# A change to a kernel

A Trainium2 kernel in raw Bass. Each change is traced through the code before it is run; then its result is given, and at the end why.

## The inputs

From the reference program:

~~~python
kernel_name = 'mk_conv_seq_d2_conv_nhwc768_r4_295d19'
~~~

The reference program's inputs, by name, type and shape:

~~~text
x: float32 [1, 48, 48, 192]
L0_conv_qkv_w: float32 [192, 576]
L0_conv_qkv_b: float32 [576]
L0_conv_proj_w: float32 [192, 192]
L0_conv_proj_b: float32 [192]
L0_conv_rel_pos_h: float32 [95, 16]
L0_conv_rel_pos_w: float32 [95, 16]
L0_conv_ln1_g: float32 [192]
L0_conv_ln1_b: float32 [192]
L0_conv_ln2_g: float32 [192]
L0_conv_ln2_b: float32 [192]
L0_conv_mlp_w1: float32 [192, 768]
L0_conv_mlp_b1: float32 [768]
L0_conv_mlp_w2: float32 [768, 192]
L0_conv_mlp_b2: float32 [192]
L1_conv_g1: float32 [192]
L1_conv_be1: float32 [192]
L1_conv_g2: float32 [192]
L1_conv_be2: float32 [192]
L1_conv_w1: float32 [8, 24, 24, 2]
L1_conv_b1: float32 [8, 24, 2]
L1_conv_w2: float32 [8, 24, 24, 2]
L1_conv_b2: float32 [8, 24, 2]
L1_conv_fc1_w: float32 [192, 768]
L1_conv_fc1_b: float32 [768]
L1_conv_fc2_w: float32 [768, 192]
L1_conv_fc2_b: float32 [192]
~~~

## The kernel

This version passes the check below. Parts that the changes do not touch are left out, as marked.

~~~python
from contextlib import ExitStack
import concourse.bass as bass
from concourse import mybir
F32 = mybir.dt.float32
F16 = mybir.dt.float16
ALU = mybir.AluOpType
ACT = mybir.ActivationFunctionType
AX = mybir.AxisListType.X
ds = bass.ds
S = 48
N = S * S
C = 192
# ... lines 13 to 16 left out
T = 96
NT = N // T
CT = 4
NC = NT // CT
CW = CT * T
HID = 4 * C
HM = HID // 128
KT = N // 128
QW = 2 * CW
NQ = N // QW
# ... lines 27 to 46 left out
WS = 256.0
# ... lines 48 to 50 left out
def wait_used(eng, sem, count):
    if not (isinstance(count, int) and count <= 0):
        eng.wait_ge(sem, count)
def norm_chunk(dve, nc, src, stats, mv, rstd, dst, sem, n, dst_free, beside_root=lambda: None):
    dve.nop(nofuse=True)
    for t in range(CT):
        ins = nc.vector.bn_stats(stats[:, t, :], src[:, t, :])
# ... lines 58 to 60 left out
    for t in range(CT):
        ins = nc.vector.bn_aggr(mv[:, t, :], stats[:, t, :])
    ins.then_inc(sem["mean"], 1)
    dve.wait_ge(sem["mean"], n + 1)
    nc.vector.tensor_scalar(rstd[:, 0, :], mv[:, :, 1], EPS, None, ALU.add).then_inc(sem["var"], 1)
# ... lines 66 to 68 left out
    for t in range(CT):
        ins = nc.vector.tensor_scalar(dst[:, t, :], src[:, t, :], mv[:, t, 0:1], rstd[:, 1, t:t + 1],
                                      ALU.subtract, ALU.mult)
    ins.then_inc(sem["out"], 1)
def norm_root(pool, nc, rstd, sem, n):
    pool.wait_ge(sem["var"], n + 1)
    nc.gpsimd.tensor_tensor(rstd[:, 1, :], rstd[:, 0, :], rstd[:, 2, :], ALU.pow).then_inc(sem["rstd"], 1)
def build(nc, d, out):
    ctx = ExitStack()
    with ctx:
        def sb(name, shape, dt=F32, where=ctx):
            return where.enter_context(nc.sbuf_tensor(name, shape, dt))
        def sem(name):
            return ctx.enter_context(nc.semaphore(name))
        def norm_sems(name):
            return {k: sem(f"{name}_{k}") for k in ("stats", "mean", "var", "rstd", "out")}
        kq_d = nc.dram_tensor("kq_d", (2, 2, C, N), F16).ap()
        qw_d = nc.dram_tensor("qw_d", (2, C, N), F16).ap()
# ... lines 87 to 92 stand in the diff
        attn = sb("attn", [T, NT, C])
        v_all = sb("v_all", [128, NH, KT, HD])
        w_qkv = sb("w_qkv", [C2 + 1, 2, 3 * C])
        w_proj = sb("w_proj", [C2 + 1, 2, C])
        w_up = [sb("w_up0", [C2, 2, 2, HID], F16)]
        w_dn = [sb("w_dn0", [128, 2, HM, C], F16)]
# ... lines 99 to 105 stand in the diff
        dft_w = sb("dft_w", [T, 4 * KF])
        idft_w = sb("idft_w", [4 * KF, T])
        dft_h = sb("dft_h", [2 * S, 2, 2 * S])
        f_w = sb("f_w", [C2, 2, 2, 2, C2])
        f_wn = sb("f_wn", [C2, 2, C2])
        f_b1 = sb("f_b1", [C2, 2, 2])
        f_b2 = sb("f_b2", [2 * S, C])
        with ExitStack() as r:
            qc0, kc0 = (sb(n, [128, N], F16, r) for n in ("qc0", "kc0"))
        xin = sb("xin", [T, CT, C])
        xh2 = [sb(f"xh{i}", [T, CT, C]) for i in range(2)]
        stats = sb("stats", [T, CT, 6])
        mv = sb("mv", [T, CT, 2])
        rstd = sb("rstd", [T, 3, CT])
        khlw = sb("khlw", [C2, 2, 2, 2, CW], F16)
        mx_p = sb("mx_p", [128, KT, MP])
        mx = sb("mx", [128, KT])
        mneg = sb("mneg", [GT, 128], F16)
        rden = sb("rden", [T, 2 * CT])
        half_of = sb("half_of", [2 * S, 2])
        with ExitStack() as r:
            rel = [sb(f"rel{i}", [2 * S, S, S], F32, r) for i in range(2)]
            rel_hi = [sb(f"rel_hi{i}", [2 * S, S, S], F16, r) for i in range(2)]
            xnt = [sb(f"xnt{i}", [C2 + 1, 2, CW], F32, r) for i in range(2)]
            xnk = [sb(f"xnk{i}", [C2 + 1, 2, CW], F32, r) for i in range(2)]
            xin2 = [xin, sb("xin1", [T, CT, C], F32, r)]
        with ExitStack() as r:
            stage = [[sb(f"stage_{part}{i}", [2 * S, H3, N], F16, r) for part in ("hi", "lo")] for i in range(2)]
        with ExitStack() as r:
            x1 = sb("x1", [T, NT, C], F32, r)
            xnt_all = sb("xnt_all", [C2, NC, 2, 2, CW], F16, r)
            r3 = sb("r3", [T, NT, C], F32, r)
        ka = sb("ka", [128, 2, N], F16)
# ... lines 139 to 145 stand in the diff
        with ExitStack() as r:
            v_ext = sb("v_ext", [128, 2, KT, 32], F32, r)
            prob = sb("prob", [128, 4, QW], F32, r)
            o_sb = sb("o_sb", [128, 2, CW], F32, r)
            w_up_f = [sb(f"w_up_f{i}", [C2, 2, HID], F32, r) for i in range(2)]
            w_dn_f = [sb(f"w_dn_f{i}", [128, HM, C], F32, r) for i in range(2)]
        with ExitStack() as r:
            hid_f = sb("hid_f", [128, HM, CW], F32, r)
        f_x = sb("f_x", [C2, 2, KG, 2, S])
        f_a = sb("f_a", [C2, 2, KG, 2, S])
        f_r = sb("f_r", [C2, 2, KG, 2, S])
        f_y = sb("f_y", [2 * S, KG, C])
        f_c = sb("f_c", [2 * S, KG, C])
        f_o = sb("f_o", [2 * S, KG, C])
        f_u = sb("f_u", [2 * S, KG, C])
        h1 = sb("h1", [T, CT, C])
        hid = sb("hid", [128, HM, 2, CW], F16)
        u_sb = sb("u_sb", [4 * KF, CT, C])
        w_up.append(sb("w_up1", [C2, 2, 2, HID], F16))
        w_dn.append(sb("w_dn1", [128, 2, HM, C], F16))
        xnt_f = sb("xnt_f", [C2, 2, CW])
        y_sb = sb("y_sb", [T, CT, C])
        f_in = sb("f_in", [2 * S, 2, KG, C])
        at_t = sb("at_t", [C2 + 1, 2, CW])
        ps = ctx.enter_context(nc.psum_tensor("ps", [128, 8, 512], F32))
# ... lines 171 to 203 left out
        op_ps = sem("op_ps")
        op_hi = sem("op_hi")
        op_lo = sem("op_lo")
# ... lines 207 to 235 left out
        up0 = {k: sem(f"mlp0_{k}") for k in ("up_ps", "act", "hi", "lo", "dn_ps", "sum")}
        up1 = {k: sem(f"mlp1_{k}") for k in ("up_ps", "act", "hi", "lo", "dn_ps", "sum")}
        ln3 = norm_sems("ln3")
        h1_mul = sem("h1_mul")
        h1_ok = sem("h1_ok")
        r3_ok = sem("r3_ok")
        fw_ps = sem("fw_ps")
        u_ok = sem("u_ok")
        u_out = sem("u_out")
        f_in_ok = [sem("f_in0"), sem("f_in1")]
        fh_ps = sem("fh_ps")
        fx_ok = sem("fx_ok")
        f1_ps = sem("f1_ps")
        fa_ok = sem("fa_ok")
        fr_ok = sem("fr_ok")
        f2_ps = sem("f2_ps")
        fy_ok = sem("fy_ok")
        fc_ok = sem("fc_ok")
        fo_ok = sem("fo_ok")
        fi_ps = sem("fi_ps")
        fu_ok = sem("fu_ok")
        fu_out = sem("fu_out")
        u2_in = sem("u2_in")
# ... lines 259 to 264 stand in the diff
        y_out = sem("y_out")
        block = ctx.enter_context(nc.Block())
        x_t = d["x"].rearrange("(t p) c -> p t c", p=T)
        out_t = out.rearrange("(t p) c -> p t c", p=T)
        NCONST = [0]
        FIRST = 16 * 5
        def load(eng, dst, src):
            eng.dma_start(dst, src, allow_slow_non_contiguous=True).then_inc(consts, 16)
            NCONST[0] += 16
        def load_weights(eng):
            load(eng, w_proj[C2:C2 + 1, 1, :], d["L0_conv_proj_b"].rearrange("(o c) -> o c", o=1))
            load(eng, w_proj[0:C2, :, :], d["L0_conv_proj_w"].rearrange("(k p) n -> p k n", p=C2))
            for i, bu in enumerate(("L0_conv_mlp_b1", "L1_conv_fc1_b")):
                load(eng, b_up[i][:, :], d[bu].rearrange("(m p) -> p m", p=128))
            load(eng, gain[1][:, :], d["L0_conv_ln2_g"].rearrange("(k p) -> p k", p=C2))
            load(eng, shift[1][:, :], d["L0_conv_ln2_b"].rearrange("(k p) -> p k", p=C2))
# ... lines 281 to 287 stand in the diff
            load(eng, dft_h[:, :, :], d["c_dft_h"])
            load(eng, f_b1[:, :, :].rearrange("p r k -> p (r k)"), d["f_b1"].rearrange("r (k p) -> p (r k)", p=C2))
            for r in range(2):
                load(eng, f_b2[r * S:(r + 1) * S, :], d["f_b2"][r:r + 1, :].to_broadcast([S, C]))
        def load_filters(eng, layer):
            eng.wait_ge(fw_zero, 1)
            for b in range(NB):
                p0 = (b % 4) * BS
                load(eng, f_w[p0:p0 + BS, layer, b // 4, :, p0:p0 + BS],
                     d["f_w"][layer, :, b].rearrange("r k o -> k r o"))
        def wait_consts(eng):
            eng.wait_ge(consts, ALL_CONSTS)
        ALL_CONSTS = 16 * (2 + 4 + 2 + 4 + 3 + 1 + 2 + 2 * NB)
        assert GU * 6 == 2 * GS * 5
        GROUP_K = LEAD % 5 + 5
        STORES = (16 * 4, 16 * 2)
        def units(first, last):
# ... lines 305 to 316 left out
        def chunk_of(x, c):
            return x[:, ds(c, 1), :, :, :].rearrange("p o k l t -> p (o k) l t")
# ... lines 319 to 324 left out
        before = [("max", 0, k) for k in range(GU)] + [("max", 1, k) for k in range(LEAD)]
# ... lines 326 to 342 left out
        assert U_HEAD % RING == 0 and MW * (MP - 1) < N <= MW * MP <= 512 * MP
# ... lines 344 to 354 left out
        def _(sp):
            def load_x(c):
                wait_used(sp, ln1["out"], c - 1)
                sp.dma_start(xin2[c % 2][:, :, :], x_t[:, c * CT:(c + 1) * CT, :]).then_inc(x_in[c % 2], 16)
            def load_q96(k, c2):
                cols = slice(2 * c2 * CW, 2 * (c2 + 1) * CW)
                for r, part in enumerate((0, 1, 0)):
                    src = (kq_d[1, part], qw_d[part])[k][:, cols].rearrange("(x m) t -> m x t", m=2 * HD)
# ... lines 363 to 374 left out
            def load_table(i):
                table = (d["c_rel_h"], d["c_rel_w"])[i]
                sp.dma_start(rel[i][:, :, :].rearrange("p x y -> p (x y)"),
                             table[0:HD].rearrange("c x y -> c (x y)").unsqueeze(0)
                             .to_broadcast([6, HD, S * S])).then_inc(rel_in[i], 16)
# ... lines 380 to 387 left out
            sp.dma_start(mask[:, :], d["c_mask"][0:2 * HD, :].unsqueeze(0).to_broadcast([3, 2 * HD, 3]))\
              .then_inc(mask_in, 16)
            for c in range(NC):
# ... lines 391 to 395 left out
                for i in (2, 3, 0, 1):
                    dst = kq_d[i // 2, :, (i % 2) * C2:(i % 2 + 1) * C2, c * CW:(c + 1) * CW]
# ... lines 398 to 402 left out
                for i in range(2):
                    dst = qw_d[:, i * C2:(i + 1) * C2, c * CW:(c + 1) * CW]
# ... lines 405 to 410 left out
            def load_c(n, p, step=None):
                parts = [(qc[p][0:HD, :], kq_d[1, 0:1, ds(n * HD, HD), :]),
                         (kc[p][0:HD, :], kq_d[0, 0:1, ds(n * HD, HD), :])]
                for ab in range(2):
                    parts.append((qc[p][HD + ab * S:HD + (ab + 1) * S, :], rel_d[ab, ds(n, 1), :, 0, :]))
# ... lines 416 to 419 left out
            def load_k(n, p, step=None):
                for r, part in enumerate((0, 0, 1)):
                    if step is not None:
                        sp.wait_ge(s_ps, step + r)
                    sp.dma_start(ka[r * HD:(r + 1) * HD, p, :],
                                 kq_d[0, part:part + 1, ds(n * HD, HD), :].rearrange("o p t -> (o p) t"))\
                      .then_inc(k_in[p], 16)
            def load_qv(n, q, b, step=None):
                def rows(ab, i):
                    return rel_d[ab, ds(n, 1), i * R3:(i + 1) * R3, :, q * QW:(q + 1) * QW]\
                        .rearrange("o r h t -> (r h) o t").to_broadcast([2 * R3, 3, QW])
                v3 = qv[:, b, :, :].rearrange("p (i j) t -> p i j t", j=3)
                parts = [(qv[r * HD:(r + 1) * HD, b, :, :],
                          kq_d[1, part:part + 1, ds(n * HD, HD), q * QW:(q + 1) * QW]
                          .rearrange("o p t -> p o t").to_broadcast([HD, NV, QW]))
                         for r, part in enumerate((0, 1, 0))]
                for i in range(3):
                    r = 3 * HD
                    parts.append((v3[r:r + 2 * R3, i, :, :], rows(0, i)))
                    r += 2 * R3
                    parts.append((v3[r:r + 2 * R3, :, i, :], rows(1, i)))
# ... lines 441 to 444 left out
            def m_through_dram(n, p, q, count):
# ... lines 446 to 449 left out
                sp.dma_start(qv[QR:QR + 1, b, :, :],
                             m_d[b:b + 1, :].unsqueeze(1).to_broadcast([1, NV, QW])).then_inc(qv_in[b], 16)
# ... lines 452 to 488 left out
            for half in range(2):
                sp.wait_ge(op_lo, (half + 1) * OT // 2)
                store_rel(0, slice(half * N // 2, (half + 1) * N // 2))
            sp.wait_ge(op_lo, 2 * OT)
            store_rel(1, slice(0, N))
            sp.wait_ge(op_lo, 2 * OT + OT // 2)
            store_rel(2, slice(0, N // 2))
# ... lines 496 to 501 left out
            store_rel(2, slice(N // 2, N))
# ... lines 503 to 507 left out
            store_rel(3, slice(0, N))
# ... lines 509 to 513 left out
            def load_mlp(i, step):
                up, dn = (("L0_conv_mlp_w1", "L0_conv_mlp_w2"), ("L1_conv_fc1_w", "L1_conv_fc2_w"))[i]
                sp.wait_ge(s_ps, step)
                sp.dma_start(w_up_f[i][:, :, :], d[up].rearrange("(k p) n -> p k n", p=C2)).then_inc(w_mlp_in, 16)
# ... lines 518 to 526 left out
            def load_xr(c):
                wait_used(sp, x1_ok, c)
                sp.dma_start(xin[:, :, :], x_t[:, ds(c * CT, CT), :]).then_inc(xr_in, 16)
            u1_t = u1_d.rearrange("(t a) r k c -> (a r k) t c", a=2)
            u2_t = u2_d.rearrange("(t a) r k c -> (a r k) t c", a=2)
            def store_u1(c):
                sp.wait_ge(u_ok, c + 1)
                sp.dma_start(u1_t[:, ds(c * CT, CT), :], u_sb[:, :, :]).then_inc(u_out, 16)
            def block0(c, more):
                if more:
# ... lines 537 to 543 left out
            def f_load(g):
                for r in range(2):
                    sp.dma_start(f_in[r * S:(r + 1) * S, g % 2, :, :],
                                 u1_d[:, r, ds(g * KG, KG), :]).then_inc(f_in_ok[g % 2], 16)
            def f_store(g):
                sp.wait_ge(fu_ok, g + 1)
                for r in range(2):
                    sp.dma_start(u2_d[:, r, ds(g * KG, KG), :],
                                 f_u[r * S:(r + 1) * S, :, :]).then_inc(fu_out, 16)
            f_load(0)
            f_load(1)
            for g in range(G):
                if g + 2 < G:
                    sp.wait_ge(fh_ps, g + 1)
                    f_load(g + 2)
                f_store(g)
            sp.wait_ge(fu_out, 32 * G)
            def load_u2(c):
                wait_used(sp, iw_ps, c)
# ... lines 563 to 575 stand in the diff
        @block.gpsimd
        def _(pool):
            nc.gpsimd.memset(rstd[:, 2, :], -0.5).then_inc(exponent, 1)
            pool.wait_ge(exponent, 1)
            for i in range(2):
                nc.gpsimd.memset(xnk[i][C2:C2 + 1, :, :], 1.0)
                ins = nc.gpsimd.memset(xnt[i][C2:C2 + 1, :, :], 1.0)
            ins.then_inc(ones_row, 1)
            pool.wait_ge(ones_row, 1)
            nc.gpsimd.memset(f_w[:, :, :, :, :], 0.0).then_inc(fw_zero, 1)
            def columns_first(c):
                wait_used(pool, kqw_out[c % 2], 32 * (c // 2))
                for i in range(2):
                    pool.wait_ge(kq_lo, 4 * c + 3 + i)
                    nc.gpsimd.tensor_copy(khlw[:, c % 2, i, :, :].rearrange("p l (w h) -> p l w h", w=S),
                                          khl[:, c % 2, 2 + i, :, :].rearrange("p l (h w) -> p l w h", w=S))\
                      .then_inc(qw_ok, 1)
# ... lines 593 to 599 left out
            nc.gpsimd.tensor_scalar(half_of[:, 0:1], mask[:, 0:1], -1.0, 1.0, ALU.mult, ALU.add).then_inc(halves, 1)
# ... lines 601 to 611 left out
            def copy_v(n, p):
                nc.gpsimd.tensor_copy(v_ext[:, p, :, 0:HD],
                                      v_all[:, ds(n, 1), :, :].rearrange("p o j c -> p (o j) c")).then_inc(v_in, 1)
# ... lines 615 to 617 left out
            for w in w_up_f + w_dn_f:
                nc.gpsimd.tensor_scalar(w[:, :, :], w[:, :, :], WS, None, ALU.mult).then_inc(w_scaled, 1)
            pool.wait_ge(w_scaled, 4)
            for i in range(2):
                for f, hi in ((w_up_f[i], w_up[i][:, :, 0, :]), (w_dn_f[i], w_dn[i][:, 0, :, :])):
                    nc.gpsimd.tensor_copy(hi, f[:, :, :]).then_inc(w_hi, 1)
            pool.wait_ge(w_hi, 4)
            for i in range(2):
                for f, hi, lo in ((w_up_f[i], w_up[i][:, :, 0, :], w_up[i][:, :, 1, :]),
                                  (w_dn_f[i], w_dn[i][:, 0, :, :], w_dn[i][:, 1, :, :])):
                    nc.gpsimd.tensor_tensor(lo, f[:, :, :], hi, ALU.subtract).then_inc(w_pair, 1)
            for i in range(1, NH // 2):
                for p in range(2):
                    pool.wait_ge(pv_ps, (2 * i + p - 1) * PAIRS)
                    copy_v(2 * i + p, p)
            wait_consts(pool)
            def lo_of_hidden(c, sems, tiles=range(HM)):
                for m in tiles:
                    pool.wait_ge(sems["hi"], c * HM + m + 1)
                    nc.gpsimd.tensor_tensor(hid[:, m, 1, :], hid_f[:, m, :], hid[:, m, 0, :],
                                            ALU.subtract).then_inc(sems["lo"], 1)
# ... lines 639 to 645 stand in the diff
                if more:
                    norm_root(pool, nc, rstd, ln2, c + 1)
                    bias_into(c + 1, 0, ln2, x1b_ok)
                if not is_at(c, 0):
                    skip(c - 1)
                norm_root(pool, nc, rstd, ln3, c)
            def skip(c):
                pool.wait_ge(h1_ok, c + 1)
                nc.gpsimd.tensor_tensor(r3[:, ds(c * CT, CT), :], h1[:, :, :], y_sb[:, :, :],
                                        ALU.add).then_inc(r3_ok, 1)
            norm_root(pool, nc, rstd, ln2, 0)
# ... lines 657 to 669 stand in the diff
            act.wait_ge(exponent, 1)
            nc.scalar.activation(f_wn[:, 0, 0:CT], rstd[:, 2, :], ACT.Copy)
            act.wait_ge(first_in, FIRST)
            nc.scalar.activation(w_qkv[0:C2, :, C:2 * C], w_qkv[0:C2, :, C:2 * C], ACT.Copy, scale=SCALE)
            nc.scalar.activation(w_qkv[C2:C2 + 1, 1, C:2 * C], w_qkv[C2:C2 + 1, 1, C:2 * C], ACT.Copy,
                                 scale=SCALE).then_inc(wk_ok, 1)
            def in_key_order(x):
                return x.rearrange("p (j a b) -> p a j b", j=3, b=R3)
            def gain_bias(c):
                act.wait_ge(t1_ps, c + 1)
                wait_used(act, v_ps, c - 1)
                for k in range(2):
                    nc.scalar.activation(xnt[c % 2][0:C2, k, :], ps[0:C2, k, 0:CW], ACT.Identity,
                                         bias=shift[0][:, k:k + 1], scale=gain[0][:, k:k + 1])
                    nc.scalar.activation(in_key_order(xnk[c % 2][0:C2, k, :]),
                                         ps[0:C2, k, 0:CW].rearrange("p (a j b) -> p a j b", j=3, b=R3),
# ... lines 686 to 696 left out
            for c in range(NC):
# ... lines 698 to 706 left out
                for i in range(4):
                    act.wait_ge(kq_ps, 4 * c + i + 1)
                    nc.scalar.activation(khl[:, c % 2, i, 0, :], ps[0:C2, 2 + i, 0:CW], ACT.Copy).then_inc(kq_hi, 1)
# ... lines 710 to 718 left out
            def attn_transposed(c, bank=4):
                act.wait_ge(at_ps, c + 1)
                wait_used(act, pr_ps, c)
                nc.scalar.activation(at_t[0:C2, :, :], ps[0:C2, bank:bank + 2, 0:CW], ACT.Copy).then_inc(att_ok, 1)
            def norm_transposed(c, i, ps_sem, done, bank=4):
                act.wait_ge(ps_sem, c + 1)
                wait_used(act, x_lo, c + i * NC)
                for k in range(2):
                    nc.scalar.activation(xnt_f[:, k, :], ps[0:C2, bank + k, 0:CW], ACT.Identity,
# ... lines 728 to 731 left out
            def period(n, p):
                for s in range(STEPS):
# ... lines 734 to 736 left out
                    nc.scalar.activation(prob[:, s4(p, s), :].rearrange("p (a b) -> p a b", a=2),
                                         ps[:, 3 + 2 * (s % 2):5 + 2 * (s % 2), 0:CW],
# ... lines 739 to 748 left out
            def out_group(n, p, q):
# ... lines 750 to 757 left out
                nc.scalar.activation(o_sb[:, par, :], ps[:, 7, 0:CW], ACT.Copy).then_inc(o_ok, 1)
# ... lines 759 to 768 left out
            def gelus(c, i, sems, between):
                wait_used(act, sems["lo"], c * HM)
                def hi(m):
                    act.wait_ge(sems["act"], c * HM + m + 1)
                    nc.scalar.activation(hid[:, m, 0, :], hid_f[:, m, :], ACT.Copy).then_inc(sems["hi"], 1)
                for m in range(HM):
# ... lines 775 to 777 left out
                    nc.scalar.activation(hid_f[:, m, :], ps[:, m % 2, 0:CW], ACT.Gelu,
                                         bias=b_up[i][:, m:m + 1], scale=1 / WS).then_inc(sems["act"], 1)
                    if m == 1:
                        wait_used(act, sems["dn_ps"], c)
# ... lines 782 to 789 left out
            def block0(c, more):
                gelus(c, 0, up0, lambda: attn_transposed(c + 1) if more else None)
                if more:
# ... lines 793 to 824 left out
            def block1(c, more):
                gelus(c, 1, up1, lambda: None)
                if more:
# ... lines 828 to 831 left out
        def _(pe):
            def mm(o, l, r, start=True, stop=True):
                return nc.tensor.matmul(o, l, r, start=start, stop=stop)
# ... lines 835 to 839 left out
            def stay_awake(count, bank, x):
                for _ in range(count):
                    mm(ps[:, bank, 0:CW], x[:, 0:128], x[:, 0:CW])
            def transposes(src, bank):
                for k in range(2):
                    for t in range(CT):
# ... lines 846 to 856 left out
            for c in range(NC):
# ... lines 858 to 860 left out
                for i in range(4):
# ... lines 862 to 864 left out
                    mm(ps[0:C2, 2 + i, 0:CW], w_qkv[0:C2, 0, col:col + C2], xn[0:C2, 0, :], stop=False)
                    mm(ps[0:C2, 2 + i, 0:CW], w_qkv[:, 1, col:col + C2], xn[:, 1, :],
# ... lines 867 to 869 left out
                for j in range(3):
                    o = ps[:, 6 + j // 2, (j % 2) * C:(j % 2 + 1) * C]
                    mm(o, xk[0:C2, 0, j * 128:(j + 1) * 128], w_qkv[0:C2, 0, 2 * C:3 * C], stop=False)
                    ins = mm(o, xk[:, 1, j * 128:(j + 1) * 128], w_qkv[:, 1, 2 * C:3 * C], start=False)
# ... lines 874 to 877 left out
            def op_tile(s, i):
# ... lines 879 to 881 left out
                for j in range(OR):
# ... lines 883 to 889 left out
                    ins = mm(o, stat[s % 2][:, r, :], x)
# ... lines 891 to 900 left out
            def ring_unit(n, p, unit, count, slot):
# ... lines 902 to 911 left out
                if kind == "max":
                    qt, w = q * GT + k // MP, k % MP * MW
                    end = min(w + MW, N)
# ... lines 915 to 920 left out
                else:
                    pe.wait_ge(o_ok, n * NQ + group + 1)
                    for t in range(CT):
# ... lines 924 to 929 left out
            def attn_transposed(c, bank=4):
# ... lines 931 to 933 left out
                transposes(attn[:, c * CT:(c + 1) * CT, :], bank).then_inc(at_ps, 1)
            def project(c, bank=6):
                pe.wait_ge(att_ok, c + 1)
                for t in range(CT):
                    for k in range(2):
                        ins = mm(ps[0:T, bank + t // 2, (t % 2) * C:(t % 2 + 1) * C],
# ... lines 940 to 951 left out
            def scores(n, p, s, j):
# ... lines 953 to 958 left out
                ins = mm_quarters(3 + 2 * (s % 2) + j, CW, ka[0:QR + 1, p, k0:k0 + 128],
                                  qv[0:QR + 1, (p + q) % 2, v, j * CW:(j + 1) * CW])
                if j == 1:
                    ins.then_inc(s_ps, 1)
            def values(n, p, s):
# ... lines 964 to 967 left out
                for e in range(2):
                    for j in range(2):
                        r = 32 * (2 * e + j)
                        ins = nc.tensor.matmul(ps[r:r + 32, 7, 0:CW], v_ext[:, p, (s + e) % GS, :],
                                               prob[:, s4(p, s + e), j * CW:(j + 1) * CW],
# ... lines 973 to 1018 left out
            def up(c, i, sems, before_tile):
                x = chunk_of(xnt_all, c)
                def hi_products(m):
                    wait_used(pe, sems["act"], c * HM + m - 1 if m > 1 or not is_at(c, 0) else 0)
                    for k in range(2):
                        for part in range(2):
                            mm(ps[:, m % 2, 0:CW], w_up[i][:, k, part, m * 128:(m + 1) * 128], x[:, k, 0, :],
                               start=(k == 0 and part == 0), stop=False)
                def lo_products(m):
                    for k in range(2):
                        ins = mm(ps[:, m % 2, 0:CW], w_up[i][:, k, 0, m * 128:(m + 1) * 128], x[:, k, 1, :],
                                 start=False, stop=(k == 1))
                    ins.then_inc(sems["up_ps"], 1)
                pe.wait_ge(x_hi, i * NC + c + 1)
                hi_products(0)
                hi_products(1)
                pe.wait_ge(x_lo, i * NC + c + 1)
                lo_products(0)
                lo_products(1)
                for m in range(2, HM):
                    if m in before_tile:
                        before_tile[m]()
# ... lines 1041 to 1058 stand in the diff
                    for t in (0, 2):
                        hi_products(t, tiles)
                pe.wait_ge(sems["lo"], (c + 1) * HM)
# ... lines 1062 to 1068 stand in the diff
            def dft(c):
                pe.wait_ge(h1_ok, c + 1)
                for j in range(2):
                    ins = mm(ps[0:4 * KF, 6 + j, 0:2 * C], dft_w[:, :],
                             h1[:, 2 * j:2 * j + 2, :].rearrange("p t c -> p (t c)"))
                ins.then_inc(fw_ps, 1)
            def block0(c, more):
                def project_next():
                    if is_at(c, 0):
                        ring_unit(NH - 1, 1, ("out", NQ - 1, 0), U_ALL - 1, FREE_BANK)
                    wait_used(pe, u_ok, c - 1)
                    project(c + 1)
                up(c, 0, up0, {2: lambda: attn_transposed(c + 1), 4: project_next} if more else {})
                if is_at(c, 0):
                    pe.wait_ge(unit_ok, U_ALL)
                down(c, 0, up0, lambda: norm_transposed(c + 1, ln2, t2_ps) if more else None)
                if c > 0:
                    if more:
# ... lines 1087 to 1093 left out
            stay_awake(34, 4, hid[:, 0, 0, :])
            dft(NC - 1)
            stay_awake(44, 4, hid[:, 0, 0, :])
            def transform(g):
                pe.wait_ge(f_in_ok[g % 2], 32 * (g // 2 + 1))
                wait_used(pe, fx_ok, g)
                for k in range(2):
                    for f in range(KG):
                        ins = mm(ps[0:C2, k, f * 2 * S:(f + 1) * 2 * S], f_in[:, g % 2, f, k * C2:(k + 1) * C2],
                                 dft_h[:, 0, :])
                ins.then_inc(fh_ps, 1)
            def layer1(g):
                pe.wait_ge(fx_ok, g + 1)
                wait_used(pe, fa_ok, g)
                for k in range(2):
                    for r in range(2):
                        o = ps[0:C2, 2 + k, r * KG * S:(r + 1) * KG * S].rearrange("p (k h) -> p k h", h=S)
                        w_r, w_i = f_w[:, 0, k, 0, :], f_w[:, 0, k, 1, :]
                        mm(o, w_r, f_x[:, k, :, r, :], stop=False)
                        ins = mm(o, f_wn[:, k, :] if r == 0 else w_i, f_x[:, k, :, 1 - r, :], start=False)
                ins.then_inc(f1_ps, 1)
            def layer2(g):
                pe.wait_ge(fr_ok, g + 1)
                wait_used(pe, fu_ok, g)
                for f in range(KG):
                    for k in range(2):
                        o = ps[0:2 * S, 4 + f // 2, (f % 2) * C + k * C2:(f % 2) * C + (k + 1) * C2]
                        mm(o, f_a[:, k, f, :, :].rearrange("p r h -> p (r h)"), f_w[:, 1, k, 0, :], stop=False)
                        ins = mm(o, f_r[:, k, f, :, :].rearrange("p r h -> p (r h)"), f_w[:, 1, k, 1, :],
                                 start=False)
                ins.then_inc(f2_ps, 1)
            def inverse(g):
                pe.wait_ge(fo_ok, g + 1)
                for j in range(-(-KG // 2)):
                    w = min(2, KG - 2 * j)
                    ins = mm(ps[0:2 * S, 4 + j, 0:w * C], dft_h[:, 1, :],
# ... lines 1130 to 1132 left out
            pe.wait_ge(up0["sum"], NC)
            pe.wait_ge(u_ok, NC)
            transform(0)
            for g in range(G):
                layer1(g)
                if g > 0:
                    inverse(g - 1)
                if g + 1 < G:
                    transform(g + 1)
                layer2(g)
            stay_awake(14, 3, hid[:, 0, 0, :])
            inverse(G - 1)
            stay_awake(42, 3, hid[:, 0, 0, :])
            def inverse_w(c):
                pe.wait_ge(u2_in, 16 * (c + 1))
                wait_used(pe, x3_ok, c)
                for j in range(2):
                    ins = mm(ps[0:T, 6 + j, 0:2 * C], idft_w[:, :],
# ... lines 1151 to 1157 stand in the diff
            stay_awake(30, 3, hid[:, 0, 0, :])
            norm_transposed(0, ln4, t4_ps)
            stay_awake(8, 3, hid[:, 0, 0, :])
            chunks(block1)
        @block.vector
        def _(dve):
            def norm1(c):
                dve.wait_ge(x_in[c % 2], 16 * (c // 2 + 1))
                norm_chunk(dve, nc, xin2[c % 2], stats, mv, rstd, xh2[c % 2], ln1, c,
                           lambda: wait_used(dve, t1_ps, c - 1))
            norm1(0)
            norm1(1)
            def table_parts(i):
                dve.wait_ge(rel_h16, i + 1)
                dve.wait_ge(halves, 1)
                nc.vector.scalar_tensor_tensor(out=rel_hi[i][:, :, :], in0=rel_hi[i][:, :, :],
                                               scalar=mask[:, 2:3], in1=rel[i][:, :, :],
                                               op0=ALU.mult, op1=ALU.add).then_inc(rel_pair, 1)
            for c in range(NC):
# ... lines 1177 to 1180 left out
                for i in range(4):
                    dve.wait_ge(kq_hi, 4 * c + i + 1)
                    lo, hi, x = khl[:, c % 2, i, 1, :], khl[:, c % 2, i, 0, :], ps[0:C2, 2 + i, 0:CW]
                    nc.vector.tensor_tensor(lo, x, hi, ALU.subtract).then_inc(kq_lo, 1)
                dve.wait_ge(v_ps, c + 1)
                for j in range(3):
                    nc.vector.tensor_copy(v_all[:, :, ds(c * 3 + j, 1), :].rearrange("p n o c -> p n (o c)"),
# ... lines 1188 to 1204 left out
            def projected(c, bank=6, beside_root=lambda: None):
                dve.wait_ge(pr_ps, c + 1)
                dve.wait_ge(xr_in, 16 * (c + 1))
                x1_c = x1[:, ds(c * CT, CT), :]
                nc.vector.tensor_tensor(x1_c.rearrange("p (a b) c -> p a (b c)", a=2), ps[0:T, bank:bank + 2, 0:2 * C],
                                        xin[:, :, :].rearrange("p (a b) c -> p a (b c)", a=2),
                                        ALU.add).then_inc(x1_ok, 1)
                dve.wait_ge(x1_ok, c + 1)
                norm_chunk(dve, nc, x1_c, stats, mv, rstd, xh2[0], ln2, c,
                           lambda: wait_used(dve, t2_ps, c), beside_root)
            def ring_unit(n, p, unit, count, slot):
# ... lines 1216 to 1218 left out
                if kind == "max":
                    if k == 0:
                        wait_used(dve, mx_red, 0 if is_at(n, 0) and group < NQ else n * NQ + group - 2)
                    nc.vector.tensor_reduce(mx_p[:, q * GT + k // MP, k % MP:k % MP + 1], ps[:, slot, 0:min(MW, N - k % MP * MW)], AX,
# ... lines 1223 to 1227 left out
                elif kind == "mt":
                    if not (is_at(n, 0) and group == 0):
                        dve.wait_ge(m_out, 16 * (n * NQ + group))
                    nc.vector.tensor_scalar(mneg[:, :], ps[0:GT, slot, 0:128], -1.0, None,
                                            ALU.mult).then_inc(unit_ok, 1)
                else:
                    o = ps[0:T, slot, 0:2 * CT * (HD + 1)].rearrange("p (t h c) -> p h t c", h=2, c=HD + 1)
# ... lines 1235 to 1239 left out
                    a = attn[:, 2 * CT * q:2 * CT * (q + 1), ds(head * HD, HD)]
                    nc.vector.tensor_tensor(a.rearrange("p (h t) c -> p h t c", h=2), o[:, :, :, 0:HD],
                                            r.unsqueeze(3).to_broadcast([T, 2, CT, HD]),
                                            ALU.mult).then_inc(unit_ok, 1)
# ... lines 1244 to 1260 left out
            def mlp_sum(c, sems, res_ok, free):
                dve.wait_ge(sems["dn_ps"], c + 1)
                dve.wait_ge(res_ok, c + 1)
                free()
                nc.vector.scalar_tensor_tensor(out=y_sb[:, :, :].rearrange("p (a b) c -> p a (b c)", a=2),
                                               in0=ps[0:T, 2:4, 0:2 * C], scalar=1 / WS,
                                               in1=x1[:, ds(c * CT, CT), :].rearrange("p (a b) c -> p a (b c)", a=2),
                                               op0=ALU.mult, op1=ALU.add).then_inc(sems["sum"], 1)
            def lo_of_hidden(c, sems, tiles):
                for m in tiles:
                    dve.wait_ge(sems["hi"], c * HM + m + 1)
                    nc.vector.tensor_tensor(hid[:, m, 1, :], hid_f[:, m, :], hid[:, m, 0, :],
                                            ALU.subtract).then_inc(sems["lo"], 1)
            def block0(c, more):
                tiles = range(POOL_TILES, HM)
                if more:
                    projected(c + 1, 6, lambda: lo_of_hidden(c, up0, tiles))
                    lo_of_input(c + 1, 0)
                else:
                    lo_of_hidden(c, up0, tiles)
                mlp_sum(c, up0, x1b_ok, lambda: wait_used(dve, r3_ok, c))
                dve.wait_ge(up0["sum"], c + 1)
                norm_chunk(dve, nc, y_sb, stats, mv, rstd, xh2[1], ln3, c, lambda: None)
                dve.wait_ge(ln3["out"], c + 1)
# ... lines 1285 to 1294 stand in the diff
                wait_used(dve, f2_ps, g)
                nc.vector.tensor_scalar(f_r[:, :, :, 0, :], f_a[:, :, :, 1, :], -1.0, None, ALU.mult)
                nc.vector.tensor_copy(f_r[:, :, :, 1, :], f_a[:, :, :, 0, :]).then_inc(fr_ok, 1)
                dve.wait_ge(f2_ps, g + 1)
                nc.vector.tensor_tensor(f_y[:, 0:4, :].rearrange("p (a b) c -> p a b c", a=2),
                                        ps[0:2 * S, 4:6, 0:2 * C].rearrange("p a (b c) -> p a b c", b=2),
                                        f_b2[:, :].unsqueeze(1).unsqueeze(1).to_broadcast([2 * S, 2, 2, C]), ALU.add)
                nc.vector.tensor_tensor(f_y[:, 4, :], ps[0:2 * S, 6, 0:C], f_b2[:, :], ALU.add).then_inc(fy_ok, 1)
                dve.wait_ge(fy_ok, g + 1)
                nc.vector.tensor_scalar(f_c[:, :, :], f_y[:, :, :], -LAM, LAM, ALU.max, ALU.min).then_inc(fc_ok, 1)
                dve.wait_ge(fc_ok, g + 1)
                wait_used(dve, fi_ps, g)
                nc.vector.tensor_tensor(f_o[:, :, :], f_y[:, :, :], f_c[:, :, :], ALU.subtract).then_inc(fo_ok, 1)
            dve.wait_ge(r3_ok, NC)
            def inverse(c, beside_root):
                dve.wait_ge(iw_ps, c + 1)
                x3_c = x1[:, ds(c * CT, CT), :]
                nc.vector.tensor_tensor(x3_c.rearrange("p (a b) c -> p a (b c)", a=2), ps[0:T, 6:8, 0:2 * C],
                                        r3[:, ds(c * CT, CT), :].rearrange("p (a b) c -> p a (b c)", a=2),
                                        ALU.add).then_inc(x3_ok, 1)
                dve.wait_ge(x3_ok, c + 1)
                norm_chunk(dve, nc, x3_c, stats, mv, rstd, xh2[0], ln4, c,
                           lambda: wait_used(dve, t4_ps, c), beside_root)
                lo_of_input(c, 1)
            def block1(c, more):
                tiles = range(POOL_TILES, HM)
                if more:
# ... lines 1322 to 1328 stand in the diff
_FLAT = ("L0_conv_qkv_w", "L0_conv_proj_w", "L0_conv_proj_b", "L0_conv_ln1_g", "L0_conv_ln1_b", "L0_conv_ln2_g",
         "L0_conv_ln2_b", "L0_conv_mlp_w1", "L0_conv_mlp_b1", "L0_conv_mlp_w2", "L0_conv_mlp_b2", "L1_conv_g1",
         "L1_conv_be1", "L1_conv_g2", "L1_conv_be2", "L1_conv_fc1_w", "L1_conv_fc1_b", "L1_conv_fc2_w",
         "L1_conv_fc2_b")
def constants():
    import numpy as np
    r = np.arange(S)
    c = {"c_ident": np.eye(128, dtype=np.float32)}
    mask = np.zeros((128, 3), np.float32)
    mask[HD:2 * HD, 0] = 1.0
    for i in range(3):
        mask[2 * HD + (2 * i + 1) * R3:2 * HD + (2 * i + 2) * R3, 0] = 1.0
        mask[HD + (2 * i + 1) * R3:HD + (2 * i + 2) * R3, 1] = 1.0
    mask[2 * HD:3 * HD, 2] = -1.0
    c["c_mask"] = mask
    rh = S - 1 - (np.arange(6)[:, None, None, None] * 8 + np.arange(8)[:, None]) + np.zeros((6, 3, 8, R3), int)
    rw = S - 1 - (np.arange(3)[:, None, None] * R3 + np.arange(R3)) + np.zeros((6, 3, 8, R3), int)
    rh, rw = rh.reshape(N), rw.reshape(N)
    x = np.arange(R3)[:, None]
    row, col = rh % R3 == x, rw % R3 == x
    c["c_onehot"] = np.concatenate([row, row, col, col, np.ones((1, N))]).astype(np.float16)
# ... lines 1350 to 1376 left out
def kernel(**inputs):
# ... lines 1378 to 1381 left out
    arrays = {"x": np.ascontiguousarray(inputs["x"]).reshape(N, C),
# ... lines 1383 to 1394 left out
    d = {k: nc.dram_tensor(f"in_{k}", a.shape, mybir.dt.from_np(a.dtype), kind="ExternalInput").ap()
         for k, a in arrays.items()}
    out = nc.dram_tensor("out_0", (N, C), F32, kind="ExternalOutput").ap()
# ... lines 1398 to 1400 left out
~~~

## The check

Each version is built for the chip and then run in the instruction-level simulator with its race detector on. The run must end, and the outputs must be finite and agree with the reference within bounds. A version can fail by a data race, a semaphore race, a deadlock, NaN or inf, wrong values, a read of memory that it has not written, or a refusal by the build. The simulator fills memory that was never written with NaN and refuses most reads of bytes that still belong to an earlier tile.

## Change 1, to the kernel above

~~~diff
--- before.py
+++ after.py
@@ -87,6 +87,7 @@
         rel_d = nc.dram_tensor("rel_d", (2, NH, S, 2, N), F16).ap()
         m_d = nc.dram_tensor("m_d", (2, QW), F16).ap()
         u1_d = nc.dram_tensor("u1_d", (S, 2, KF, C), F32).ap()
+        x3_d = nc.dram_tensor("x3_d", (N, C), F32).ap()
         u2_d = nc.dram_tensor("u2_d", (S, 2, KF, C), F32).ap()
         with ExitStack() as r:
             khl = sb("khl", [C2, 2, 4, 2, CW], F16, r)
@@ -99,7 +100,7 @@
         b_up = [sb(f"b_up{i}", [128, HM]) for i in range(2)]
         gain = [sb(f"gain{i}", [C2, 2]) for i in range(3)]
         shift = [sb(f"shift{i}", [C2, 2]) for i in range(3)]
-        rows = sb("rows", [T, 4, C])
+        rows = sb("rows", [128, 4, C])
         ident = sb("ident", [128, 128])
         mask = sb("mask", [2 * S, 3])
         sel = sb("sel", [128, 2, HD + 1])
@@ -139,7 +140,9 @@
         qv = sb("qv", [128, 2, NV, QW], F16)
         qc1, kc1 = (sb(n, [128, N], F16) for n in ("qc1", "kc1"))
         qc, kc = (qc0, qc1), (kc0, kc1)
-        spare = sb("spare", [128, 2 * N], F16)
+        x3t = sb("x3t", [128, 2, 3, C])
+        y_o = sb("y_o", [128, 3, C])
+        spare = sb("spare", [128, C], F32)
         with ExitStack() as r:
             q96 = [sb(f"q96_{k}", [2 * S, 2, H3, N], F16, r) for k in ("h", "w")]
             stat = [sb(f"stat{i}", [2 * S, S, 2 * S], F16, r) for i in range(2)]
@@ -259,6 +262,8 @@
         iw_ps = sem("iw_ps")
         x3_ok = sem("x3_ok")
         x3b_ok = sem("x3b_ok")
+        x3_out = sem("x3_out")
+        x3t_in = [sem("x3t_in0"), sem("x3t_in1")]
         ln4 = norm_sems("ln4")
         t4_ps = sem("t4_ps")
         xn4_ok = sem("xn4_ok")
@@ -281,7 +286,7 @@
             load(eng, gain[2][:, :], d["L1_conv_g2"].rearrange("(k p) -> p k", p=C2))
             load(eng, shift[2][:, :], d["L1_conv_be2"].rearrange("(k p) -> p k", p=C2))
             for i, nm in enumerate(("L0_conv_mlp_b2", "L1_conv_g1", "L1_conv_be1", "L1_conv_fc2_b")):
-                load(eng, rows[:, i, :], d[nm].rearrange("(o c) -> o c", o=1).to_broadcast([T, C]))
+                load(eng, rows[:, i, :], d[nm].rearrange("(o c) -> o c", o=1).to_broadcast([128, C]))
         def load_transforms(eng):
             load(eng, dft_w[:, :], d["c_dft_w"])
             load(eng, idft_w[:, :], d["c_idft_w"])
@@ -563,13 +568,24 @@
                 sp.dma_start(u_sb[:, :, :], u2_t[:, ds(c * CT, CT), :]).then_inc(u2_in, 16)
             def store_out(c):
                 sp.wait_ge(up1["sum"], c + 1)
-                sp.dma_start(out_t[:, ds(c * CT, CT), :], y_sb[:, :, :]).then_inc(y_out, 16)
+                sp.dma_start(out[c * CW:(c + 1) * CW, :].rearrange("(j p) c -> p j c", p=128), y_o[:, :, :])\
+                  .then_inc(y_out, 16)
+            def to_wide_tiles(c):
+                rows_c = x3_d[c * CW:(c + 1) * CW, :]
+                sp.wait_ge(x3_ok, c + 1)
+                sp.dma_start(rows_c.rearrange("(t p) c -> p t c", p=T), x1[:, ds(c * CT, CT), :]).then_inc(x3_out, 16)
+                sp.wait_ge(x3_out, 16 * (c + 1))
+                sp.dma_start(x3t[:, c % 2, :, :], rows_c.rearrange("(j p) c -> p j c", p=128))\
+                  .then_inc(x3t_in[c % 2], 16)
             def block1(c, more):
                 if more:
                     load_u2(c + 1)
                 if not is_at(c, 0):
                     store_out(c - 1)
+                if more:
+                    to_wide_tiles(c + 1)
             load_u2(0)
+            to_wide_tiles(0)
             chunks(block1)
             store_out(NC - 1)
             sp.wait_ge(y_out, 16 * NC)
@@ -639,7 +655,7 @@
             def bias_into(c, row, norm, done):
                 pool.wait_ge(norm["out"], c + 1)
                 x1_c = x1[:, ds(c * CT, CT), :]
-                nc.gpsimd.tensor_tensor(x1_c, x1_c, rows[:, row:row + 1, :].to_broadcast([T, CT, C]),
+                nc.gpsimd.tensor_tensor(x1_c, x1_c, rows[0:T, row:row + 1, :].to_broadcast([T, CT, C]),
                                         ALU.add).then_inc(done, 1)
             def block0(c, more):
                 lo_of_hidden(c, up0, range(POOL_TILES))
@@ -657,13 +673,17 @@
             bias_into(0, 0, ln2, x1b_ok)
             chunks(block0)
             skip(NC - 1)
+            def bias_into_wide(c):
+                pool.wait_ge(x3t_in[c % 2], 16 * (c // 2 + 1))
+                x = x3t[:, c % 2, :, :]
+                nc.gpsimd.tensor_tensor(x, x, rows[:, 3:4, :].to_broadcast([128, 3, C]), ALU.add).then_inc(x3b_ok, 1)
             def block1(c, more):
                 lo_of_hidden(c, up1, range(POOL_TILES))
                 if more:
                     norm_root(pool, nc, rstd, ln4, c + 1)
-                    bias_into(c + 1, 3, ln4, x3b_ok)
+                    bias_into_wide(c + 1)
             norm_root(pool, nc, rstd, ln4, 0)
-            bias_into(0, 3, ln4, x3b_ok)
+            bias_into_wide(0)
             chunks(block1)
         @block.scalar
         def _(act):
@@ -1041,18 +1061,19 @@
                     hi_products(m)
                     lo_products(m)
             def down(c, i, sems, half_way):
+                W, late = (T, (1, 3)) if i == 0 else (128, (1,))
                 def hi_products(t, tiles):
                     for m in tiles:
                         for part in range(2):
-                            mm(down_tile(t), hid[:, m, 0, t * T:(t + 1) * T], w_dn[i][:, part, m, :],
+                            mm(down_tile(t), hid[:, m, 0, t * W:(t + 1) * W], w_dn[i][:, part, m, :],
                                start=(m == 0 and part == 0), stop=False)
                 def lo_products(t):
                     for m in range(HM):
-                        ins = mm(down_tile(t), hid[:, m, 1, t * T:(t + 1) * T], w_dn[i][:, 0, m, :],
+                        ins = mm(down_tile(t), hid[:, m, 1, t * W:(t + 1) * W], w_dn[i][:, 0, m, :],
                                  start=False, stop=(m == HM - 1))
                     return ins
                 def down_tile(t):
-                    return ps[0:T, 2 + t // 2, (t % 2) * C:(t % 2 + 1) * C]
+                    return ps[0:W, 2 + t // 2, (t % 2) * C:(t % 2 + 1) * C]
                 wait_used(pe, sems["sum"], c)
                 for tiles in (range(HM - 2), range(HM - 2, HM - 1), range(HM - 1, HM)):
                     pe.wait_ge(sems["hi"], c * HM + tiles.stop)
@@ -1062,7 +1083,7 @@
                 for t in (0, 2):
                     lo_products(t)
                 half_way()
-                for t in (1, 3):
+                for t in late:
                     hi_products(t, range(HM))
                     ins = lo_products(t)
                 ins.then_inc(sems["dn_ps"], 1)
@@ -1151,7 +1172,9 @@
                              u_sb[:, 2 * j:2 * j + 2, :].rearrange("p t c -> p (t c)"))
                 ins.then_inc(iw_ps, 1)
             def block1(c, more):
-                up(c, 1, up1, {2: lambda: inverse_w(c + 1)} if more else {})
+                if more:
+                    inverse_w(c + 1)
+                up(c, 1, up1, {})
                 down(c, 1, up1, lambda: norm_transposed(c + 1, ln4, t4_ps) if more else None)
             pe.wait_ge(fu_ok, G)
             inverse_w(0)
@@ -1285,10 +1308,10 @@
                 wait_used(dve, fw_ps, c)
                 wait_used(dve, r3_ok, c)
                 nc.vector.tensor_tensor(h1[:, :, :], xh2[1][:, :, :],
-                                        rows[:, 1:2, :].to_broadcast([T, CT, C]), ALU.mult).then_inc(h1_mul, 1)
+                                        rows[0:T, 1:2, :].to_broadcast([T, CT, C]), ALU.mult).then_inc(h1_mul, 1)
                 dve.wait_ge(h1_mul, c + 1)
                 nc.vector.tensor_tensor(h1[:, :, :], h1[:, :, :],
-                                        rows[:, 2:3, :].to_broadcast([T, CT, C]), ALU.add).then_inc(h1_ok, 1)
+                                        rows[0:T, 2:3, :].to_broadcast([T, CT, C]), ALU.add).then_inc(h1_ok, 1)
             chunks(block0)
             for g in range(G):
                 dve.wait_ge(fa_ok, g + 1)
@@ -1322,7 +1345,16 @@
                     inverse(c + 1, lambda: lo_of_hidden(c, up1, tiles))
                 else:
                     lo_of_hidden(c, up1, tiles)
-                mlp_sum(c, up1, x3b_ok, lambda: wait_used(dve, y_out, 16 * c))
+                dve.wait_ge(up1["dn_ps"], c + 1)
+                dve.wait_ge(x3b_ok, c + 1)
+                wait_used(dve, y_out, 16 * c)
+                x3 = x3t[:, c % 2, :, :].rearrange("p t c -> p (t c)")
+                y = y_o[:, :, :].rearrange("p t c -> p (t c)")
+                nc.vector.scalar_tensor_tensor(out=y[:, 0:2 * C], in0=ps[:, 2, 0:2 * C], scalar=1 / WS,
+                                               in1=x3[:, 0:2 * C], op0=ALU.mult, op1=ALU.add)
+                nc.vector.scalar_tensor_tensor(out=y[:, 2 * C:3 * C], in0=ps[:, 3, 0:C], scalar=1 / WS,
+                                               in1=x3[:, 2 * C:3 * C], op0=ALU.mult, op1=ALU.add)\
+                  .then_inc(up1["sum"], 1)
             inverse(0, lambda: None)
             chunks(block1)
         assert NCONST[0] == ALL_CONSTS, (NCONST[0], ALL_CONSTS)
~~~

### Trace

1. The diff in order:
 - New DRAM tensor `x3_d` (N, C) F32.
 - `rows` grows from T = 96 to 128 partitions, same bytes per partition.
 - `spare` [128, 2*N] F16 becomes `x3t` [128,2,3,C], `y_o` [128,3,C] and `spare` [128,C] F32.
 - New semaphores `x3_out` and `x3t_in[2]`.
 - The `rows` loads broadcast to 128.
 - SP: `store_out` reads `y_o`, and `to_wide_tiles` goes x1 -> `x3_d` -> `x3t[c % 2]`.
 - Pool: `bias_into` slices `rows`; `bias_into_wide` replaces it for layer 1.
 - PE: `down` uses W = 128 and tiles 0, 2, 1 for i = 1; `inverse_w(c + 1)` moves ahead of `up`.
 - DVE: `rows[0:T]` slices, and a two-part sum into `y_o` from PSUM banks 2 and 3.

2. Names and constants. NT = 2304/96 = 24, NC = 6, CW = 384 = 3*128, so each chunk has three 128-row tiles. The number of `load` calls is unchanged, so `ALL_CONSTS` still agrees. `c % 2` as a list index needs an integer; the PE's `block0` writes `if c > 0:` on the same kind of argument, although the body of `chunks` is left out.

3. `down` for i = 1: `t` = 0 uses bank 2 columns 0..191, `t` = 2 uses bank 3 columns 0..191, and `t` = 1 uses bank 2 columns 192..383. `for t in late` opens t = 1 only after t = 0 has closed with `lo_products(0)`. By the Trainium skill's PSUM page, a first matmul clears bits, not data, so t = 0 keeps its finished sums. The DVE reads `ps[:, 2, 0:2 * C]` and `ps[:, 3, 0:C]`, tiles 0, 1, 2 in order, behind `dve.wait_ge(up1["dn_ps"], c + 1)`. The increment sits on the last matmul, and matmuls complete in order. One PSUM input and one SBUF input are legal. No fault here.

4. Does moving `inverse_w` make a cycle? At c = 0 the PE wants `u2_in` 32. SP issues `load_u2(1)` first in `block1(0)`, after `to_wide_tiles(0)`, which needs `x3_ok` 1 and hence only `inverse_w(0)`. At c = 2, `load_u2(3)` follows `to_wide_tiles(2)`, which needs `x3_ok` 3 from the DVE's `inverse(2)` in its `block1(1)`, fed by the PE's `inverse_w(2)`. At c = 5 nothing more is loaded. No cycle.

5. Is `x3t[c % 2]` overwritten while its own earlier data are in use? `to_wide_tiles(c + 1)` follows `store_out(c - 1)`, whose `sp.wait_ge(up1["sum"], c)` means that chunk c-1, the last user of that slot, has been summed. The DRAM read-back waits `x3_out` 16*(c+1), one DMA at a time. `y_o` is reused after `wait_used(dve, y_out, 16 * c)`. These orderings hold between the new tensors themselves.

6. Where do the new tensors lie? The nested `ExitStack` blocks release their space, so later `sb` calls reuse it. `qc0, kc0` (2*4608 = 9216 B) followed by `xin` and `xh2` (3*3072 = 9216 B) show the pattern. With base b after `half_of`, bytes per partition:
 - `x1`: 24*192*4 = 18432, b+0..18432.
 - `xnt_all`: 6*2*2*384*2 = 18432, up to b+36864.
 - `r3`: 18432, b+36864..55296.
 After their release:
 - `ka`: 2*2304*2 = 9216.
 - `qv`: `v3` splits NV into (i j) with j = 3 and i in range(3), so NV = 9 and the size is 2*9*768*2 = 27648, up to 36864.
 - `qc1, kc1`: 9216, up to 46080.
 - The old `spare`: 2*2304*2 = 9216, b+46080..55296, exactly to the end of `r3`.

7. The new layout puts `x3t` (4608 B) at b+46080..50688, `y_o` (2304 B) at b+50688..52992, and `spare` (768 B) up to b+53760. The old `spare` therefore kept its place off the tail of `r3`; the new tensors stand inside it. An `r3` chunk has 4*192*4 = 3072 B: chunk 3 is b+46080..49152, chunk 4 b+49152..52224, chunk 5 b+52224..55296. Slot 0 of `x3t` is b+46080..48384, wholly in chunk 3.

8. Is `r3` chunk 3 dead by then? No. The DVE's `inverse(3)` adds `r3[:, ds(c * CT, CT), :]` in `block1(2)`. `to_wide_tiles(0)` fills slot 0 after `x3_ok` 1, and the DVE's chunk-0 sum waits for it through `x3b_ok` 1. On every schedule chunk 3 of `r3` is gone before `inverse(3)` reads it.

9. Are later accesses to those bytes ordered? Take `to_wide_tiles(2)`, in SP's `block1(1)`, whose load writes slot 0 after `x3_ok` 3 and `x3_out` 48. The DVE reaches `inverse(3)` after the chunk-1 sum, having waited `x3b_ok` only to 2; its wait is `iw_ps` 4. That needs `u2_in` 64 from `load_u2(3)`, which SP issues after the slot-0 load but without waiting for its completion. The Trainium skill's DMA page says that two DMAs on one queue are not ordered in completion. The PE reaches `inverse_w(3)` after `down(1)`, which needs the Pool's `lo_of_hidden(1)`; that comes before `bias_into_wide(2)`, the only wait for `x3t_in[0]` 32. So neither the slot-0 DMA write nor the Pool's in-place add is ordered with the DVE's read of `r3` chunk 3. `to_wide_tiles(3)` repeats this with slot 1 against `inverse(4)`.

10. The shift below `spare`. What follows now starts at b+53760 instead of 55296. `hid_f` and then `f_x` cover the last 1536 B of `r3` chunk 5. The Pool's `skip(5)` writes chunk 5 on `h1_ok` 6; the DVE's `dve.wait_ge(r3_ok, NC)` comes after all groups, and no printed wait orders ScalarE's `f_x` fill with it. `q96` also begins 1536 B inside the tail of the stage buffers, if H3 is 3, an earlier overlap whose uses are in left-out lines.

11. Forecast. Steps 6 to 9 give damaged `r3` values, certain on every schedule, plus unordered accesses to the same SBUF bytes that the race detector meets during the run. The latter should come first. The build should go through, since the total shrinks by 1536 B and the shapes agree.

Verdict before the run: it fails with a data race (chance of passing: 4 in 100).

### Result

The version failed with a data race.

~~~text
RaceCondition: Single-core race (core 0)
WRITE(v_ext) without proper synchronization with prior op WRITE(stage_lo1) which is DVE instruction #152, but this WRITE is only synchronized with DVE instructions through #150.
Prior Instruction I-20516 : DVE TensorTensor wait:S[op_hi]>=30 out=[dt.float16@stage_lo1_set+30:[[6912, 96], [48, 144], [1, 6]]] in=[dt.float32@ps_set+1024:[[4096, 96], [1, 144], [512, 2], [144, 3]], dt.float16@stage_hi1_set+30:[[6912, 96], [48, 144], [1, 6]]] op=AluOpType.subtract  update:S[op_lo]++1
Current Instruction I-1326 :  PL Memset wait:S[op_ps]>=32 out=[dt.float32@v_ext_set+16:[[1152, 128], [32, 36]]] mode=Const constant=1065353216 
~~~

## Trying a fix

The message sets Pool's Memset of `v_ext`, waiting `op_ps` >= 32, against DVE instruction #152, which writes `stage_lo1`; Pool is ordered only behind #150. The `stage` pitch of 6912 F16 elements is 13824 B, so four buffers fill b+0..55296 and `stage_lo1` holds b+41472..55296. The old `spare` ended at 55296. The shortened `spare` line ends the trio at 53760, so `v_ext` enters the last 1536 B of `stage_lo1`: the shift of step 10, met by another pair. The repair is to return every later tensor to its place and also take `x3t` and `y_o` off `r3` (steps 7 to 9), since both stand at b+46080..52992. Restoring `spare` and allocating the two after `at_t` does both and moves nothing else; padding alone would leave the `r3` overlap.

~~~diff
--- before.py
+++ after.py
@@ -141,7 +141,5 @@
         qc1, kc1 = (sb(n, [128, N], F16) for n in ("qc1", "kc1"))
         qc, kc = (qc0, qc1), (kc0, kc1)
-        x3t = sb("x3t", [128, 2, 3, C])
-        y_o = sb("y_o", [128, 3, C])
-        spare = sb("spare", [128, C], F32)
+        spare = sb("spare", [128, 2 * N], F16)
         with ExitStack() as r:
             q96 = [sb(f"q96_{k}", [2 * S, 2, H3, N], F16, r) for k in ("h", "w")]
@@ -171,4 +169,6 @@
         f_in = sb("f_in", [2 * S, 2, KG, C])
         at_t = sb("at_t", [C2 + 1, 2, CW])
+        x3t = sb("x3t", [128, 2, 3, C])
+        y_o = sb("y_o", [128, 3, C])
         ps = ctx.enter_context(nc.psum_tensor("ps", [128, 8, 512], F32))
         first_in = sem("first_in")
~~~

Old addresses return, and `r3` is left whole. With KG = 5, `at_t` ends near b+125184 and `stat1` at b+129024, so the new pair raises the peak by about 3072 B, to roughly 208000 B, below 208 KiB. `x3t` now covers the tail of `stat1`, whose likely matmul reads precede `iw_ps` and hence `x3_ok`. The slot, `y_o` and DRAM handshakes hold on recounting. The risks left are the space total and omitted lines. Chance of passing: 87 in 100.

The patched version passed the check.

The run confirms both moves together; it was not run on a chip. The patch cures the fault, adds no waits and keeps the whole change. It gives up the 1536 B saving and raises the peak by 3072 B. No run tested `spare` alone, so no run shows the harm of the `r3` overlap. The forecast of roughly 208000 B rests partly on left-out constants such as `MP` and `KF`, so it is an estimate; the build shows only that the total fits.

## Why change 1 failed

Two engines may write the same bytes only with a wait between them. The message states this, and the Trainium skill's architecture page warns of unsynced access to the same memory. Before the change these lines needed no such wait: the old `spare` ended where the stage buffers end, so their bytes were disjoint from those of `v_ext`. A chip is exposed too: the late subtract can overwrite a constant of `v_ext`, or the Memset can spoil a stage value (not run).

The trace in hindsight. The class was right, but the pair named first was another. Step 10 held the deciding 1536 B shift and the stage overlap but named only `hid_f`, `f_x` and `q96`, and left it open. Step 11 is false in "The latter should come first": the reported pair is a Memset of `v_ext` and a subtract into `stage_lo1`, and neither is an access to the tensor `r3`. Step 7 is false in "kept its place off the tail of `r3`": the old `spare` lay over that tail, b+46080..55296, and, with no use in the printed lines, it kept the later tensors off it. The layout of steps 6 and 7 recounts: 36864 + 9216 = 46080, and 46080 - 36864 = 9216 = 3*3072, so `x3t` did start at `r3` chunk 3. That second fault is likely real, but no run showed it; the patched version does not have it. Step 10's H3 of 3 is settled by the row of 6912. Step 2 rested on the left-out body of `chunks`.

To carry over. When a tensor in a hand-packed SBUF layout is resized, add up the bytes up to each later tensor and compare every one, not only the new names, with the released buffers it now overlaps and the waits between their users.
